# A change to a kernel

A Trainium2 kernel in raw Bass. Each change is traced through the code before it is run; then its result is given, and at the end why.

## The inputs

The reference program's inputs, by name, type and shape:

~~~text
L0_attn_a_x: float32 [16, 256, 128]
L0_attn_a_w_in: float32 [384, 128]
L0_attn_a_b_in: float32 [384]
L0_attn_a_w_out: float32 [128, 128]
L0_attn_a_b_out: float32 [128]
L0_attn_b_W_x: float32 [128, 96]
L0_attn_b_W_dt: float32 [64, 128]
L0_attn_b_b_dt: float32 [128]
L0_attn_b_A_log: float32 [128, 16]
L0_attn_b_D: float32 [128]
L0_attn_b_W_out: float32 [128, 128]
L0_attn_b_b_out: float32 [128]
L0_ffn_gate_w: float32 [128, 8]
L0_ffn_w1: float32 [8, 128, 512]
L0_ffn_w2: float32 [8, 512, 128]
~~~

## The kernel

This version passes the check below. Parts that the changes do not touch are left out, as marked.

~~~python
from contextlib import ExitStack
import concourse.bass as bass
from concourse import mybir
P = 128
F32 = mybir.dt.float32
BF16 = mybir.dt.bfloat16
F32R = mybir.dt.float32r
U32 = mybir.dt.uint32
ALU = mybir.AluOpType
ACT = mybir.ActivationFunctionType
AX = mybir.AxisListType
LN_EPS = 1e-5
SCAN_EPS = 1e-12
class Progress:
    def __init__(self, sem, events):
        self.sem, self.events, self.told = sem, events, 0
    def at(self, event, b):
        return self.sem, b * len(self.events) + (self.events.index(event) + 1)
    def done(self, event):
        assert self.events[self.told % len(self.events)] == event, (event, self.events[self.told % len(self.events)])
        self.told += 1
        return self.sem, 1
def moe_hybrid_kernel(nc, x, wqT, wkT, wvT, b_qk, b_v, woT, b_o, W_x, W_dt, b_dt, A_logT, D_skip, W_out, b_out2,
                      gate_w, w1, w2, out):
    NSEQ, L, D = x.shape
    T = L // P
    H = 16
    DH = D // H
    E, _, FF = w1.shape
    FC = FF // P
    R = W_dt.shape[0]
    N = A_logT.shape[0] // D
    SCALE = float(DH) ** -0.5
    assert D == P and T == 2 and FC == 4 and E == 8 and N == 16
    HALVES = 2 * E
    NSC = 3
    ROUNDS = T * H // 2
    CHUNKS = T * N * D // 512
    x_v = x.rearrange("b (c p) d -> b p c d", p=P)
    out_v = out.rearrange("b (c p) d -> b p c d", p=P)
    ctx = ExitStack()
    with ctx:
        def sb(name, shape, dt=F32):
            return ctx.enter_context(nc.sbuf_tensor(name, shape, dt))
        def bank(name):
            return ctx.enter_context(nc.psum_tensor(name, [P, 512], F32))
        def sem(name):
            return ctx.enter_context(nc.semaphore(name))
        ident = sb("ident", [P, P])
        upto = sb("upto", [P, P])
        after = sb("after", [P, P])
        ones = sb("ones", [P, P])
        iota8 = sb("iota8", [P, E])
        tick = sb("tick", [P, 1])
        head_mask = sb("head_mask", [P, 4])
        ln_eps = sb("ln_eps", [P, 1])
        scan_eps = sb("scan_eps", [P, 1])
        wq_s = sb("wq_s", [P, P])
        wk_s = sb("wk_s", [P, P])
        wv_s = sb("wv_s", [P, P])
        bqk_s = sb("bqk_s", [P, 2])
        bv_s = sb("bv_s", [P, P])
        wo_s = sb("wo_s", [P, P])
        bo_s = sb("bo_s", [P, P])
# ... lines 65 to 69 left out
        wout_s = sb("wout_s", [P, P])
# ... lines 71 to 84 left out
        a_rs = sb("a_rs", [P, T])
        a_xn = sb("a_xn", [P, T, P])
        a_xnT = sb("a_xnT", [P, L])
        q4 = sb("q4", [P, 4, L])
        kT = sb("kT", [P, L])
        v_s = sb("v_s", [P, T, P])
        nmx = sb("nmx", [P, T, H])
        Z = sb("Z", [P, T, H])
        rz = sb("rz", [P, T, H])
        attsum = sb("attsum", [P, T, H])
        probs = sb("probs", [P, NSC, 2, L], BF16)
        o_s = sb("o_s", [P, T, P])
        oT = sb("oT", [P, L])
        xb1 = sb("xb1", [P, T, P])
        s_st = sb("s_st", [P, T, 6])
        s_mv = sb("s_mv", [P, T, 2])
# ... lines 101 to 103 left out
        uT = sb("uT", [P, L])
        dlrT = sb("dlrT", [R, L])
        bc = sb("bc", [P, T, 2 * N])
        dpre = sb("dpre", [P, T, P])
        dneg = sb("dneg", [P, T, P])
        dexp = sb("dexp", [P, T, P])
        dlog = sb("dlog", [P, T, P])
        delta = sb("delta", [P, T, P])
        du = sb("du", [P, T, P])
        Rs = sb("Rs", [P, T, P])
        Ea = sb("Ea", [P, T, N * D])
        rr = sb("rr", [P, T, N * D])
        Pb = sb("Pb", [P, T, N * D])
        y_s = sb("y_s", [P, T, P])
        uD = sb("uD", [P, T, P])
        yD = sb("yD", [P, T, P])
        yT = sb("yT", [P, L])
        xb2 = sb("xb2", [P, T, P])
        p_st = sb("p_st", [P, T, 6])
        p_mv = sb("p_mv", [P, T, 2])
# ... lines 124 to 128 left out
        top = sb("top", [P, T, 8])
# ... lines 130 to 138 left out
        xs = sb("xs", [P, T, E, P])
# ... lines 140 to 142 left out
        hid_l = sb("hid_l", [P, 2, FC, L], F32R)
# ... lines 144 to 148 left out
        sc = [bank(f"sc_bank{n}") for n in range(NSC)]
        ma = bank("mix_bank")
        mp = bank("prep_bank")
        w_attn, w_scan, w_gate, w_w1, w_w2 = (sem(f"w_{n}") for n in ("attn", "scan", "gate", "w1", "w2"))
        c_pool, c_dve, c_act = sem("const_pool"), sem("const_dve"), sem("const_act")
        s_xin = sem("xin_loaded")
        s_out = sem("out_stored")
        rounds = range(ROUNDS)
        attn_dve = Progress(sem("attn_dve"), ["st0", "stats0", "stats1", "xn0", "xn", "q", "v"] + [f"max{r}" for r in rounds]
                            + ["rz", "attsum", "o", "x1"])
        attn_act = Progress(sem("attn_act"), ["ln", "rstd", "xnT", "k"] + [f"exp{r}" for r in rounds] + ["oT"])
        attn_pe = Progress(sem("attn_pe"), ["xnT", "qk", "v"] + [f"score{r}" for r in rounds] + ["oT", "out"])
        attn_pool = Progress(sem("attn_pool"), ["xb"])
        chunks = range(CHUNKS)
        scan_dve = Progress(sem("scan_dve"), ["st0", "stats0", "stats1", "u0", "u", "dpre", "dneg", "delta", "du", "P0", "P1", "P2", "X0", "P3",
                                              "X1", "P4", "X2", "P5", "X3", "P6", "X4", "y0", "P7", "X5", "X6", "X7", "y", "yD", "x3"])
        scan_act = Progress(sem("scan_act"), ["ln", "rstd", "uT", "dlr", "bc", "exp", "log", "R", "E0"]
                            + [f"{w}{k - (w != 'E')}" for k in range(1, CHUNKS) for w in "ELr"] + [f"L{CHUNKS - 1}", f"r{CHUNKS - 1}", "yT"])
        scan_pe = Progress(sem("scan_pe"), ["uT", "xdbl", "dpre", "R"] + [f"S{k}" for k in chunks] + ["yT", "out"])
        scan_pool = Progress(sem("scan_pool"), [f"arg{k}" for k in chunks] + ["uD", "xb"])
        prep_dve, prep_act, prep_pe, prep_pool, exp_pe, exp_act, exp_dve, fin_pe, fin_act, fin_dve = ({} for _ in range(10))
        for ly in (1, 2):
            prep_dve[ly] = Progress(sem(f"prep{ly}_dve"), ["st0", "stats0", "stats1", "xn0", "xn", "lg", "top0", "top1", "topi",
                                                           "diff", "sum", "rec", "w", "hot", "hotw", "comb"]
                                    + [f"xs{r}" for r in range(E // 2)])
            prep_act[ly] = Progress(sem(f"prep{ly}_act"), ["ln", "rstd", "xnT", "texp"] + [f"xs{r}" for r in range(E // 2)])
            prep_pe[ly] = Progress(sem(f"prep{ly}_pe"), ["xnT", "lg"] + [f"xs{r}" for r in range(E // 2)])
# ... lines 176 to 182 left out
        def has(b):
            return not isinstance(b, int) or 0 <= b < NSEQ
        def wait_latest(eng, *uses):
            for progress, event, b in uses:
                if has(b):
                    eng.wait_ge(*progress.at(event, b))
                    return
        def previous_pass(ly, b):
            return ((2, b - 2), (1, b - 1)) if ly == 1 else ((1, b + 1), (2, b - 1))
        PREP_ROUNDS = {13: 0, 14: 1, 15: 2, 16: 3}
        ROUND_HALVES = range(3, 15)
        def run(eng, phase1, phase2):
            def step(i):
                phase1(i)
                phase2(i)
            for i in range(4):
                step(i)
            with eng.Fori(4, NSEQ - 1) as i:
                step(i)
            for i in range(NSEQ - 1, NSEQ + 3):
                step(i)
        last_round = [max(r for r in rounds if r % NSC == n) for n in range(NSC)]
        last_chunk = [max(k for k in chunks if k % NSC == n) for n in range(NSC)]
        def attn_rounds(half):
            if half not in ROUND_HALVES:
                return range(0)
            n, k = len(ROUND_HALVES), half - ROUND_HALVES[0]
            return range(k * ROUNDS // n, (k + 1) * ROUNDS // n)
        def round_bank(r):
            return (mp, ma)[r % 2]
        def quarter(k):
            return k // 4, slice((k % 4) * 512, (k % 4 + 1) * 512), range((k % 4) * 4, (k % 4) * 4 + 4)
        block = ctx.enter_context(nc.Block())
        @block.sync
        def _(sp):
            def load_x(b):
                if not isinstance(b, int) or b > 0:
                    sp.wait_ge(*attn_pool.at("xb", b - 1))
                sp.dma_start(xin[:], x_v[b]).then_inc(s_xin, 16)
            def store(b):
                sp.wait_ge(*fin_dve[2].at("x", b))
                sp.dma_start(out_v[b], xo[:]).then_inc(s_out, 16)
            load_x(0)
            for dst, src in ((wq_s, wqT), (wk_s, wkT), (wv_s, wvT), (bqk_s, b_qk), (wo_s, woT)):
                sp.dma_start(dst[:], src).then_inc(w_attn, 16)
            for dst, src in ((bv_s, b_v), (bo_s, b_o)):
                sp.dma_start(dst[:], src.partition_broadcast(P)).then_inc(w_attn, 16)
            sp.dma_start(gate_s[:], gate_w).then_inc(w_gate, 16)
            sp.dma_start(w1_s.rearrange("p (e f) -> p e f", e=E), w1.rearrange("e d f -> d e f")).then_inc(w_w1, 16)
            sp.dma_start(w2_s.rearrange("p (e k d) -> p e k d", e=E, k=FC),
                         w2.rearrange("e (k f) d -> f e k d", f=P)).then_inc(w_w2, 16)
            def phase1(i):
                if has(i - 3):
                    store(i - 3)
            def phase2(i):
                if not isinstance(i, int) or i + 1 < NSEQ:
                    load_x(i + 1)
            for i in range(4):
                phase1(i)
                phase2(i)
            with sp.Fori(4, NSEQ - 1) as i:
                phase1(i)
                phase2(i)
            for i in range(NSEQ - 1, NSEQ + 3):
                phase1(i)
                phase2(i)
            sp.wait_ge(s_out, 16 * NSEQ)
        W_ATTN = 16 * 7
        W_SCAN = 16 * 7
        @block.gpsimd
        def _(pool):
            for dst, src in ((wx_s, W_x), (wdt_s, W_dt), (wout_s, W_out)):
                pool.dma_start(dst[:], src).then_inc(w_scan, 16)
            for dst, src in ((bdt_s, b_dt), (Abc, A_logT), (D_s, D_skip), (bout_s, b_out2)):
                pool.dma_start(dst[:], src.partition_broadcast(P)).then_inc(w_scan, 16)
# ... lines 258 to 274 left out
            def attn_residual(b):
# ... lines 276 to 278 left out
                pool.tensor_tensor(xb1[:], xin[:], bo_s[:].unsqueeze(1).broadcast_to([P, T, P]),
                                   ALU.add).then_inc(*attn_pool.done("xb"))
            def scan_exponents(b, k):
                c, s, _ = quarter(k)
                if k == 0:
                    pool.wait_ge(*scan_act.at("R", b))
                    pool.wait_ge(c_dve, 2)
                    wait_latest(pool, (scan_dve, "y", b - 1))
                pool.tensor_tensor(Ea[:, c, s].rearrange("p (n d) -> p n d", d=D), Rs[:, c].unsqueeze(1).broadcast_to([P, 4, D]),
                                   Abc[:, s].rearrange("p (n d) -> p n d", d=D), ALU.mult).then_inc(*scan_pool.done(f"arg{k}"))
            def scan_rest(b):
                pool.wait_ge(*scan_dve.at("u", b))
# ... lines 291 to 305 left out
            def phase1(i):
                if has(i):
                    attn_residual(i)
                if has(i - 2):
                    prep_scale(2, i - 2, 0)
                    prep_scale(2, i - 2, 1)
# ... lines 312 to 327 left out
        def _(act):
# ... lines 329 to 336 left out
            def rstd(progress, dve, b, mv, lv, rs):
                act.wait_ge(*dve.at("stats1", b))
                act.activation(lv[:], mv[:, :, 1], ACT.Ln, bias=ln_eps[:]).then_inc(*progress.done("ln"))
                act.wait_ge(*progress.at("ln", b))
                act.activation(rs[:], lv[:], ACT.Exp, scale=-0.5).then_inc(*progress.done("rstd"))
            def attn_xnT(b):
                act.wait_ge(*attn_pe.at("xnT", b))
                act.activation(a_xnT[:], ma[:, 0:L], ACT.Copy).then_inc(*attn_act.done("xnT"))
            def attn_k(b):
                act.wait_ge(*attn_dve.at("q", b))
                act.activation(kT[:], ma[:, L:2 * L], ACT.Identity, bias=bqk_s[:, 1:2]).then_inc(*attn_act.done("k"))
            def attn_exp(b, r):
                c, h = r // (H // 2), 2 * (r % (H // 2))
                act.wait_ge(*attn_dve.at(f"max{r}", b))
                act.activation(probs[:, r % NSC, 0], sc[r % NSC][:, 0:L], ACT.Exp, bias=nmx[:, c, h:h + 1],
                               accum_out=Z[:, c, h:h + 1])
                act.activation(probs[:, r % NSC, 1], sc[r % NSC][:, L:2 * L], ACT.Exp, bias=nmx[:, c, h + 1:h + 2],
                               accum_out=Z[:, c, h + 1:h + 2]).then_inc(*attn_act.done(f"exp{r}"))
            def attn_oT(b):
                act.wait_ge(*attn_pe.at("oT", b))
                act.activation(oT[:], ma[:, 0:L], ACT.Copy).then_inc(*attn_act.done("oT"))
            def scan_uT(b):
                act.wait_ge(*scan_pe.at("uT", b))
                act.activation(uT[:], ma[:, 0:L], ACT.Copy).then_inc(*scan_act.done("uT"))
            def scan_xdbl(b):
                act.wait_ge(*scan_pe.at("xdbl", b))
                act.activation(dlrT[:], ma[0:R, 0:L], ACT.Copy).then_inc(*scan_act.done("dlr"))
                act.activation(bc[:], ma[:, L:L + T * 2 * N].rearrange("p (c n) -> p c n", c=T),
                               ACT.Copy).then_inc(*scan_act.done("bc"))
            def scan_softplus(b):
                act.wait_ge(*scan_dve.at("dneg", b))
                act.activation(dexp[:], dneg[:], ACT.Exp).then_inc(*scan_act.done("exp"))
                act.wait_ge(*scan_act.at("exp", b))
                act.activation(dlog[:], dexp[:], ACT.Ln, bias=ones[:, 0:1]).then_inc(*scan_act.done("log"))
            def scan_R(b):
                act.wait_ge(*scan_pe.at("R", b))
                act.activation(Rs[:], ma[:, 0:T * P].rearrange("p (c d) -> p c d", c=T),
                               ACT.Copy).then_inc(*scan_act.done("R"))
            def scan_E(b, k):
                c, s, _ = quarter(k)
# ... lines 377 to 393 left out
                    scan_r(b, k - 1)
            def scan_yT(b):
                act.wait_ge(*scan_pe.at("yT", b))
                act.activation(yT[:], mp[:, 0:L], ACT.Copy).then_inc(*scan_act.done("yT"))
            def prep_xnT(ly, b):
                act.wait_ge(*prep_pe[ly].at("xnT", b))
                act.activation(p_xnT[:], mp[:, 0:L], ACT.Copy).then_inc(*prep_act[ly].done("xnT"))
            def prep_texp(ly, b):
                act.wait_ge(*prep_dve[ly].at("diff", b))
                act.activation(texp[:], tdiff[:], ACT.Exp).then_inc(*prep_act[ly].done("texp"))
            def prep_xsT(ly, b, r):
                act.wait_ge(*prep_pe[ly].at(f"xs{r}", b))
                wait_latest(act, *((exp_pe[l], f"h{2 * r + 1}1", n) for l, n in previous_pass(ly, b)))
                act.activation(xsT_h[:, 2 * r:2 * r + 2, :], round_bank(r)[:].rearrange("p (e t) -> p e t", e=2),
                               ACT.Copy).then_inc(*prep_act[ly].done(f"xs{r}"))
# ... lines 409 to 415 left out
            def phase1(i):
                for half in range(HALVES + 1):
                    if half % 2 == 1 and has(i - 1):
                        hidden(1, i - 1, half // 2, 1)
                    if half == 0 and has(i - 3):
                        fin_acc(2, i - 3)
                    if half <= 1 and has(i - 2):
                        scan_exps(i - 2, 7 + half)
                    if half == 0 and has(i):
                        if isinstance(i, int) and i == 0:
                            rstd(attn_act, attn_dve, 0, a_mv, a_lv, a_rs)
                        attn_xnT(i)
                    if half == 2 and has(i):
                        attn_k(i)
                    if half == 5 and has(i - 2):
                        scan_yT(i - 2)
                    if half == 7 and has(i - 2):
                        rstd(prep_act[2], prep_dve[2], i - 2, p_mv, p_lv, p_rs)
                    if half == 8 and has(i - 2):
                        prep_xnT(2, i - 2)
                    if half == 10 and has(i - 2):
                        prep_texp(2, i - 2)
                    if half in PREP_ROUNDS and has(i - 2):
                        prep_xsT(2, i - 2, PREP_ROUNDS[half])
                    if has(i):
                        for r in attn_rounds(half - 1):
                            attn_exp(i, r)
                    if half % 2 == 0 and half < HALVES and has(i - 1):
                        hidden(1, i - 1, half // 2, 0)
# ... lines 445 to 477 left out
        @block.vector
        def _(dve):
            dve.wait_ge(c_pool, 6 + E + 3)
            dve.tensor_reduce(head_mask[:], ident[:].rearrange("p (g j d) -> p j g d", j=4, d=DH), AX.XY,
                              ALU.add).then_inc(c_dve, 1)
            dve.wait_ge(c_act, 1)
            dve.tensor_scalar(Abc[:], Abc[:], -1.0, None, ALU.mult).then_inc(c_dve, 1)
            dve.wait_ge(c_dve, 1)
            dve.tensor_scalar(head_mask[:], head_mask[:], SCALE, None, ALU.mult).then_inc(c_dve, 1)
            dve.wait_ge(c_dve, 3)
            dve.wait_ge(w_attn, W_ATTN)
            dve.wait_ge(w_scan, W_SCAN)
            dve.wait_ge(c_act, 2)
            dve.tensor_tensor(w1_l[:], w1_s, w1_h[:].bitcast(F32), ALU.subtract).then_inc(c_dve, 1)
            dve.wait_ge(c_act, 3)
            dve.tensor_tensor(w2_l[:], w2_s, w2_h[:].bitcast(F32), ALU.subtract).then_inc(c_dve, 1)
            def stats(progress, b, src, st, mv):
                dve.bn_stats(st[:, 0, :], src[:, 0, :])
# ... lines 496 to 500 left out
            def normalise(progress, act_progress, b, src, mv, rs, dst, events):
                dve.wait_ge(*act_progress.at("rstd", b))
                for c in range(T):
                    dve.tensor_scalar(dst[:, c, :], src[:, c, :], mv[:, c, 0:1], rs[:, c:c + 1], ALU.subtract,
                                      ALU.mult).then_inc(*progress.done(events[c]))
            def attn_stats(b):
                dve.wait_ge(s_xin, 16 * (b + 1))
                stats(attn_dve, b, xin, a_st, a_mv)
            def attn_norm(b):
                normalise(attn_dve, attn_act, b, xin, a_mv, a_rs, a_xn, ("xn0", "xn"))
            def attn_q(b):
                dve.wait_ge(*attn_pe.at("qk", b))
                for j in range(4):
                    last = dve.tensor_scalar(q4[:, j, :], ma[:, 0:L], bqk_s[:, 0:1], head_mask[:, j:j + 1], ALU.add, ALU.mult)
                last.then_inc(*attn_dve.done("q"))
            def attn_v(b):
                dve.wait_ge(*attn_pe.at("v", b))
                dve.tensor_tensor(v_s[:], ma[:, 0:T * P].rearrange("p (c d) -> p c d", c=T),
                                  bv_s[:].unsqueeze(1).broadcast_to([P, T, P]), ALU.add).then_inc(*attn_dve.done("v"))
            def attn_max(b, r):
                c, h = r // (H // 2), 2 * (r % (H // 2))
                dve.wait_ge(*attn_pe.at(f"score{r}", b))
                dve.tensor_reduce(nmx[:, c, h:h + 2], sc[r % NSC][:].rearrange("p (h m) -> p h m", h=2), AX.X, ALU.max,
                                  negate=True).then_inc(*attn_dve.done(f"max{r}"))
            def attn_out(b):
                dve.wait_ge(*attn_act.at(f"exp{ROUNDS - 1}", b))
                dve.reciprocal(rz[:], Z[:]).then_inc(*attn_dve.done("rz"))
                dve.wait_ge(*attn_dve.at("rz", b))
                dve.tensor_tensor(attsum[:], Z[:], rz[:], ALU.mult).then_inc(*attn_dve.done("attsum"))
                dve.wait_ge(*attn_dve.at("attsum", b))
                dve.tensor_tensor(o_s[:].rearrange("p c (h d) -> p (c h) d", d=DH), v_s[:].rearrange("p c (h d) -> p (c h) d", d=DH),
                                  attsum[:].rearrange("p c h -> p (c h)").unsqueeze(2).broadcast_to([P, T * H, DH]),
                                  ALU.mult).then_inc(*attn_dve.done("o"))
            def attn_add(b):
                dve.wait_ge(*attn_pe.at("out", b))
                wait_latest(dve, (fin_dve[1], "x", b - 1))
                dve.wait_ge(*attn_pool.at("xb", b))
# ... lines 538 to 544 left out
            def scan_dpre(b):
# ... lines 546 to 549 left out
                dve.scalar_tensor_tensor(out=dneg[:], in0=dpre[:], scalar=-1.0, in1=dpre[:], op0=ALU.mult,
                                         op1=ALU.min).then_inc(*scan_dve.done("dneg"))
            def scan_delta(b):
                dve.wait_ge(*scan_act.at("log", b))
                dve.scalar_tensor_tensor(out=delta[:], in0=dpre[:], scalar=0.0, in1=dlog[:], op0=ALU.max,
                                         op1=ALU.add).then_inc(*scan_dve.done("delta"))
                dve.wait_ge(*scan_dve.at("delta", b))
                dve.tensor_tensor(du[:], delta[:], u_s[:], ALU.mult).then_inc(*scan_dve.done("du"))
            def scan_inputs(b, k):
                c, _, states = quarter(k)
# ... lines 560 to 576 left out
            def scan_y(b, c):
                dve.wait_ge(*scan_dve.at(f"X{4 * c + 3}", b))
                dve.tensor_reduce(y_s[:, c, :], Ea[:, c].rearrange("p (n d) -> p d n", n=N), AX.X,
                                  ALU.add).then_inc(*scan_dve.done("y" if c else "y0"))
            def scan_skip(b):
                dve.wait_ge(*scan_pool.at("uD", b))
                dve.wait_ge(*scan_dve.at("y", b))
                dve.tensor_tensor(yD[:], y_s[:], uD[:], ALU.add).then_inc(*scan_dve.done("yD"))
            def scan_add(b):
                dve.wait_ge(*scan_pe.at("out", b))
                wait_latest(dve, (fin_dve[2], "x", b - 1))
                dve.wait_ge(*scan_pool.at("xb", b))
                dve.tensor_tensor(x3[:], mp[:, 0:T * P].rearrange("p (c d) -> p c d", c=T), xb2[:],
# ... lines 590 to 653 left out
            def phase1(i):
                for half in range(HALVES + 1):
# ... lines 656 to 663 left out
                        scan_weigh(i - 2, 5 + half)
                    if half == 1 and has(i - 3):
                        fin_add(2, i - 3)
                    if half == 1 and has(i):
                        attn_q(i)
                    if half == 3 and has(i):
                        attn_v(i)
                    if half == 3 and has(i - 2):
                        scan_y(i - 2, 1)
# ... lines 673 to 730 left out
        def _(pe):
# ... lines 732 to 735 left out
            def transposes(dst, src, progress, event):
                for c in range(T):
                    last = pe.transpose(dst[:, c * P:(c + 1) * P], src[:, c, :], ident[:])
                last.then_inc(*progress.done(event))
            def token_products(dst, srcT, w, progress, event):
                for c in range(T):
                    last = pe.matmul(dst[:, c * P:(c + 1) * P], srcT[:, c * P:(c + 1) * P], w[:], start=True, stop=True)
                last.then_inc(*progress.done(event))
            def attn_xnT(b):
                wait_latest(pe, (prep_dve[1], f"xs{E // 2 - 1}", b - 1))
                pe.wait_ge(*attn_dve.at("xn", b))
                transposes(ma, a_xn, attn_pe, "xnT")
            def attn_qk(b):
                pe.wait_ge(*attn_act.at("xnT", b))
                pe.matmul(ma[:, 0:L], wq_s[:], a_xnT[:], start=True, stop=True)
                pe.matmul(ma[:, L:2 * L], wk_s[:], a_xnT[:], start=True, stop=True).then_inc(*attn_pe.done("qk"))
            def attn_v(b):
                pe.wait_ge(*attn_act.at("k", b))
                token_products(ma, a_xnT, wv_s, attn_pe, "v")
            def attn_score(b, r):
                c, h = r // (H // 2), 2 * (r % (H // 2))
                if r == 0:
                    pe.wait_ge(*attn_act.at("k", b))
                if r >= NSC:
                    pe.wait_ge(*attn_act.at(f"exp{r - NSC}", b))
                else:
                    wait_latest(pe, (scan_dve, f"X{last_chunk[r]}", b - 2), (attn_act, f"exp{last_round[r]}", b - 1))
                g = slice(32 * (h // 4), 32 * (h // 4) + 32)
                for n in range(2):
                    last = pe.matmul(sc[r % NSC][:, n * L:(n + 1) * L], q4[g, h % 4 + n, c * P:(c + 1) * P], kT[g, :],
                                     start=True, stop=True)
                last.then_inc(*attn_pe.done(f"score{r}"))
            def attn_oT(b):
                wait_latest(pe, (prep_dve[2], f"xs{E // 2 - 1}", b - 2), (attn_dve, "v", b))
                pe.wait_ge(*attn_dve.at("o", b))
                transposes(ma, o_s, attn_pe, "oT")
            def attn_proj(b):
                wait_latest(pe, (fin_dve[1], "x", b - 1))
                pe.wait_ge(*attn_act.at("oT", b))
                token_products(mp, oT, wo_s, attn_pe, "out")
            def scan_uT(b):
                wait_latest(pe, (attn_act, "oT", b + 1), (prep_dve[2], f"xs{E // 2 - 1}", b - 1))
                pe.wait_ge(*scan_dve.at("u", b))
                transposes(ma, u_s, scan_pe, "uT")
# ... lines 780 to 794 left out
            def scan_sums(b, k):
# ... lines 796 to 801 left out
                if c == 1:
                    pe.matmul(sc[k % NSC][:], ones[:], Pb[:, 0, s], start=True, stop=False)
                pe.matmul(sc[k % NSC][:], upto[:], Pb[:, c, s], start=(c == 0), stop=True).then_inc(*scan_pe.done(f"S{k}"))
            def scan_yT(b):
                wait_latest(pe, (fin_dve[2], "x", b - 1), (prep_dve[1], f"xs{E // 2 - 2}", b + 1))
                pe.wait_ge(*scan_dve.at("yD", b))
                transposes(mp, yD, scan_pe, "yT")
            def scan_proj(b):
                pe.wait_ge(*scan_act.at("yT", b))
                token_products(mp, yT, wout_s, scan_pe, "out")
            def prep_xnT(ly, b):
                pe.wait_ge(*prep_dve[ly].at("xn", b))
                transposes(mp, p_xn, prep_pe[ly], "xnT")
            def prep_logits(ly, b):
# ... lines 816 to 874 left out
                    expert_down(ly, b, half // 2 - 1)
            def phase1(i):
                if isinstance(i, int) and i == 1:
                    pe.wait_ge(c_dve, 5)
                for half in range(HALVES):
                    if half < 2 and has(i - 2):
                        scan_sums(i - 2, 6 + half)
                    if half == 1 and has(i - 3):
                        fin_t(2, i - 3)
                    if half == 0 and has(i):
                        attn_xnT(i)
                    if half == 1 and has(i):
                        attn_qk(i)
                    if half == 3 and has(i):
                        attn_v(i)
                    if half == 5 and has(i - 2):
                        scan_yT(i - 2)
                    if half == 6 and has(i - 2):
                        scan_proj(i - 2)
                    if half == 8 and has(i - 2):
                        prep_xnT(2, i - 2)
                    if half == 9 and has(i - 2):
                        prep_logits(2, i - 2)
                    if half in PREP_ROUNDS and has(i - 2):
                        prep_xsT(2, i - 2, PREP_ROUNDS[half])
                    if has(i):
                        for r in attn_rounds(half):
                            attn_score(i, r)
                    if has(i - 1):
                        experts(1, i - 1, half)
                if has(i - 1):
                    expert_down(1, i - 1, E - 1)
                if has(i - 2):
                    prep_xsT(2, i - 2, E // 2 - 1)
# ... lines 909 to 936 left out
                if has(i):
                    prep_xsT(1, i, E // 2 - 1)
            run(pe, phase1, phase2)
_DRAM = ["x", "wqT", "wkT", "wvT", "b_qk", "b_v", "woT", "b_o", "W_x", "W_dt", "b_dt", "A_logT", "D", "W_out", "b_out",
         "gate_w", "w1", "w2"]
def kernel(**inputs):
    import numpy as _np
# ... lines 944 to 947 left out
    D = a["L0_attn_a_x"].shape[-1]
    H = 16
    w_in = a["L0_attn_a_w_in"].reshape(H, 3, D // H, D)
    b_in = a["L0_attn_a_b_in"].reshape(H, 3, D // H)
    host = {
        "x": a["L0_attn_a_x"],
        "wqT": w_in[:, 0].reshape(D, D).T, "wkT": w_in[:, 1].reshape(D, D).T, "wvT": w_in[:, 2].reshape(D, D).T,
        "b_qk": b_in[:, 0:2].transpose(0, 2, 1).reshape(D, 2), "b_v": b_in[:, 2].reshape(D),
        "woT": a["L0_attn_a_w_out"].T, "b_o": a["L0_attn_a_b_out"],
        "W_x": a["L0_attn_b_W_x"], "W_dt": a["L0_attn_b_W_dt"], "b_dt": a["L0_attn_b_b_dt"],
        "A_logT": a["L0_attn_b_A_log"].T.reshape(-1), "D": a["L0_attn_b_D"],
# ... lines 959 to 963 left out
    for name in _DRAM:
        v = _np.ascontiguousarray(host[name])
        arrays[f"in_{name}"] = v
        args.append(nc.dram_tensor(f"in_{name}", v.shape, _mybir.dt.from_np(v.dtype), kind="ExternalInput").ap())
    shape = a["L0_attn_a_x"].shape
    args.append(nc.dram_tensor("out_0", shape, F32, kind="ExternalOutput").ap())
# ... lines 970 to 973 left out
~~~

## The check

Each version is built for the chip and then run in the instruction-level simulator with its race detector on. The run must end, and the outputs must be finite and agree with the reference within bounds. A version can fail by a data race, a semaphore race, a deadlock, NaN or inf, wrong values, a read of memory that it has not written, or a refusal by the build. The simulator fills memory that was never written with NaN and refuses most reads of bytes that still belong to an earlier tile.

## Change 1, to the kernel above

~~~diff
--- before.py
+++ after.py
@@ -20,7 +20,7 @@
         assert self.events[self.told % len(self.events)] == event, (event, self.events[self.told % len(self.events)])
         self.told += 1
         return self.sem, 1
-def moe_hybrid_kernel(nc, x, wqT, wkT, wvT, b_qk, b_v, woT, b_o, W_x, W_dt, b_dt, A_logT, D_skip, W_out, b_out2,
+def moe_hybrid_kernel(nc, x, wqkT, wvT, b_qk, b_v, woT, b_o, W_x, W_dt, b_dt, A_logT, D_skip, W_out, b_out2,
                       gate_w, w1, w2, out):
     NSEQ, L, D = x.shape
     T = L // P
@@ -34,7 +34,9 @@
     assert D == P and T == 2 and FC == 4 and E == 8 and N == 16
     HALVES = 2 * E
     NSC = 3
-    ROUNDS = T * H // 2
+    ROUNDS = H
+    HG = 4
+    LOW_COPY = (2, 1)
     CHUNKS = T * N * D // 512
     x_v = x.rearrange("b (c p) d -> b p c d", p=P)
     out_v = out.rearrange("b (c p) d -> b p c d", p=P)
@@ -52,13 +54,13 @@
         ones = sb("ones", [P, P])
         iota8 = sb("iota8", [P, E])
         tick = sb("tick", [P, 1])
-        head_mask = sb("head_mask", [P, 4])
+        copy_rows = sb("copy_rows", [P, 4])
         ln_eps = sb("ln_eps", [P, 1])
         scan_eps = sb("scan_eps", [P, 1])
-        wq_s = sb("wq_s", [P, P])
-        wk_s = sb("wk_s", [P, P])
+        wqk_s = sb("wqk_s", [P, HG, 2, P])
         wv_s = sb("wv_s", [P, P])
-        bqk_s = sb("bqk_s", [P, 2])
+        bqk_s = sb("bqk_s", [P, HG, 2])
+        bqk_m = sb("bqk_m", [P, HG, 2])
         bv_s = sb("bv_s", [P, P])
         wo_s = sb("wo_s", [P, P])
         bo_s = sb("bo_s", [P, P])
@@ -85,16 +87,13 @@
         a_rs = sb("a_rs", [P, T])
         a_xn = sb("a_xn", [P, T, P])
         a_xnT = sb("a_xnT", [P, L])
-        q4 = sb("q4", [P, 4, L])
-        kT = sb("kT", [P, L])
+        qk = sb("qk", [P, HG, 2, L], F32R)
         v_s = sb("v_s", [P, T, P])
         nmx = sb("nmx", [P, T, H])
         Z = sb("Z", [P, T, H])
         rz = sb("rz", [P, T, H])
         attsum = sb("attsum", [P, T, H])
-        probs = sb("probs", [P, NSC, 2, L], BF16)
-        o_s = sb("o_s", [P, T, P])
-        oT = sb("oT", [P, L])
+        probs = sb("probs", [P, NSC, T, L], BF16)
         xb1 = sb("xb1", [P, T, P])
         s_st = sb("s_st", [P, T, 6])
         s_mv = sb("s_mv", [P, T, 2])
@@ -106,8 +105,6 @@
         bc = sb("bc", [P, T, 2 * N])
         dpre = sb("dpre", [P, T, P])
         dneg = sb("dneg", [P, T, P])
-        dexp = sb("dexp", [P, T, P])
-        dlog = sb("dlog", [P, T, P])
         delta = sb("delta", [P, T, P])
         du = sb("du", [P, T, P])
         Rs = sb("Rs", [P, T, P])
@@ -116,8 +113,6 @@
         Pb = sb("Pb", [P, T, N * D])
         y_s = sb("y_s", [P, T, P])
         uD = sb("uD", [P, T, P])
-        yD = sb("yD", [P, T, P])
-        yT = sb("yT", [P, L])
         xb2 = sb("xb2", [P, T, P])
         p_st = sb("p_st", [P, T, 6])
         p_mv = sb("p_mv", [P, T, 2])
@@ -154,10 +149,27 @@
         s_xin = sem("xin_loaded")
         s_out = sem("out_stored")
         rounds = range(ROUNDS)
-        attn_dve = Progress(sem("attn_dve"), ["st0", "stats0", "stats1", "xn0", "xn", "q", "v"] + [f"max{r}" for r in rounds]
+        GROUP_HALVES = range(1, 1 + HG)
+        V_HALF = 5
+        ROUND_HALVES = range(3, 15)
+        def attn_rounds(half):
+            if half not in ROUND_HALVES:
+                return range(0)
+            n, k = len(ROUND_HALVES), half - ROUND_HALVES[0]
+            return range(k * ROUNDS // n, (k + 1) * ROUNDS // n)
+        def in_halves(group, v, score, later=0):
+            events = []
+            for half in range(HALVES + 1):
+                if half in GROUP_HALVES:
+                    events.append(f"{group}{half - 1}")
+                if half == V_HALF and v:
+                    events.append(v)
+                events += [f"{score}{r}" for r in attn_rounds(half - later)]
+            return events
+        attn_dve = Progress(sem("attn_dve"), ["st0", "stats0", "stats1", "xn0", "xn"] + in_halves("qk", "v", "max")
                             + ["rz", "attsum", "o", "x1"])
-        attn_act = Progress(sem("attn_act"), ["ln", "rstd", "xnT", "k"] + [f"exp{r}" for r in rounds] + ["oT"])
-        attn_pe = Progress(sem("attn_pe"), ["xnT", "qk", "v"] + [f"score{r}" for r in rounds] + ["oT", "out"])
+        attn_act = Progress(sem("attn_act"), ["ln", "rstd", "xnT"] + in_halves("qk", None, "exp", 1) + ["oT"])
+        attn_pe = Progress(sem("attn_pe"), ["xnT"] + in_halves("qk", "v", "score") + ["oT", "out"])
         attn_pool = Progress(sem("attn_pool"), ["xb"])
         chunks = range(CHUNKS)
         scan_dve = Progress(sem("scan_dve"), ["st0", "stats0", "stats1", "u0", "u", "dpre", "dneg", "delta", "du", "P0", "P1", "P2", "X0", "P3",
@@ -190,7 +202,6 @@
         def previous_pass(ly, b):
             return ((2, b - 2), (1, b - 1)) if ly == 1 else ((1, b + 1), (2, b - 1))
         PREP_ROUNDS = {13: 0, 14: 1, 15: 2, 16: 3}
-        ROUND_HALVES = range(3, 15)
         def run(eng, phase1, phase2):
             def step(i):
                 phase1(i)
@@ -203,13 +214,10 @@
                 step(i)
         last_round = [max(r for r in rounds if r % NSC == n) for n in range(NSC)]
         last_chunk = [max(k for k in chunks if k % NSC == n) for n in range(NSC)]
-        def attn_rounds(half):
-            if half not in ROUND_HALVES:
-                return range(0)
-            n, k = len(ROUND_HALVES), half - ROUND_HALVES[0]
-            return range(k * ROUNDS // n, (k + 1) * ROUNDS // n)
         def round_bank(r):
             return (mp, ma)[r % 2]
+        def qk_bank(g):
+            return (ma, mp)[g % 2]
         def quarter(k):
             return k // 4, slice((k % 4) * 512, (k % 4 + 1) * 512), range((k % 4) * 4, (k % 4) * 4 + 4)
         block = ctx.enter_context(nc.Block())
@@ -223,7 +231,7 @@
                 sp.wait_ge(*fin_dve[2].at("x", b))
                 sp.dma_start(out_v[b], xo[:]).then_inc(s_out, 16)
             load_x(0)
-            for dst, src in ((wq_s, wqT), (wk_s, wkT), (wv_s, wvT), (bqk_s, b_qk), (wo_s, woT)):
+            for dst, src in ((wqk_s, wqkT), (wv_s, wvT), (bqk_s, b_qk), (wo_s, woT)):
                 sp.dma_start(dst[:], src).then_inc(w_attn, 16)
             for dst, src in ((bv_s, b_v), (bo_s, b_o)):
                 sp.dma_start(dst[:], src.partition_broadcast(P)).then_inc(w_attn, 16)
@@ -247,7 +255,7 @@
                 phase1(i)
                 phase2(i)
             sp.wait_ge(s_out, 16 * NSEQ)
-        W_ATTN = 16 * 7
+        W_ATTN = 16 * 6
         W_SCAN = 16 * 7
         @block.gpsimd
         def _(pool):
@@ -282,7 +290,7 @@
                 c, s, _ = quarter(k)
                 if k == 0:
                     pool.wait_ge(*scan_act.at("R", b))
-                    pool.wait_ge(c_dve, 2)
+                    pool.wait_ge(c_dve, 6)
                     wait_latest(pool, (scan_dve, "y", b - 1))
                 pool.tensor_tensor(Ea[:, c, s].rearrange("p (n d) -> p n d", d=D), Rs[:, c].unsqueeze(1).broadcast_to([P, 4, D]),
                                    Abc[:, s].rearrange("p (n d) -> p n d", d=D), ALU.mult).then_inc(*scan_pool.done(f"arg{k}"))
@@ -342,19 +350,23 @@
             def attn_xnT(b):
                 act.wait_ge(*attn_pe.at("xnT", b))
                 act.activation(a_xnT[:], ma[:, 0:L], ACT.Copy).then_inc(*attn_act.done("xnT"))
-            def attn_k(b):
-                act.wait_ge(*attn_dve.at("q", b))
-                act.activation(kT[:], ma[:, L:2 * L], ACT.Identity, bias=bqk_s[:, 1:2]).then_inc(*attn_act.done("k"))
+            def attn_qk(b, g):
+                act.wait_ge(*attn_pe.at(f"qk{g}", b))
+                if g == 0:
+                    act.wait_ge(c_dve, 5)
+                for n in range(2):
+                    last = act.activation(qk[:, g, n, :], qk_bank(g)[:, n * L:(n + 1) * L], ACT.Identity, bias=bqk_m[:, g, n:n + 1],
+                                          scale=copy_rows[:, LOW_COPY[n]:LOW_COPY[n] + 1])
+                last.then_inc(*attn_act.done(f"qk{g}"))
             def attn_exp(b, r):
-                c, h = r // (H // 2), 2 * (r % (H // 2))
                 act.wait_ge(*attn_dve.at(f"max{r}", b))
-                act.activation(probs[:, r % NSC, 0], sc[r % NSC][:, 0:L], ACT.Exp, bias=nmx[:, c, h:h + 1],
-                               accum_out=Z[:, c, h:h + 1])
-                act.activation(probs[:, r % NSC, 1], sc[r % NSC][:, L:2 * L], ACT.Exp, bias=nmx[:, c, h + 1:h + 2],
-                               accum_out=Z[:, c, h + 1:h + 2]).then_inc(*attn_act.done(f"exp{r}"))
+                for c in range(T):
+                    last = act.activation(probs[:, r % NSC, c], sc[r % NSC][:, c * L:(c + 1) * L], ACT.Exp, bias=nmx[:, c, r:r + 1],
+                                          accum_out=Z[:, c, r:r + 1])
+                last.then_inc(*attn_act.done(f"exp{r}"))
             def attn_oT(b):
                 act.wait_ge(*attn_pe.at("oT", b))
-                act.activation(oT[:], ma[:, 0:L], ACT.Copy).then_inc(*attn_act.done("oT"))
+                act.activation(a_xnT[:], ma[:, 0:L], ACT.Copy).then_inc(*attn_act.done("oT"))
             def scan_uT(b):
                 act.wait_ge(*scan_pe.at("uT", b))
                 act.activation(uT[:], ma[:, 0:L], ACT.Copy).then_inc(*scan_act.done("uT"))
@@ -365,9 +377,9 @@
                                ACT.Copy).then_inc(*scan_act.done("bc"))
             def scan_softplus(b):
                 act.wait_ge(*scan_dve.at("dneg", b))
-                act.activation(dexp[:], dneg[:], ACT.Exp).then_inc(*scan_act.done("exp"))
+                act.activation(dneg[:], dneg[:], ACT.Exp).then_inc(*scan_act.done("exp"))
                 act.wait_ge(*scan_act.at("exp", b))
-                act.activation(dlog[:], dexp[:], ACT.Ln, bias=ones[:, 0:1]).then_inc(*scan_act.done("log"))
+                act.activation(dneg[:], dneg[:], ACT.Ln, bias=ones[:, 0:1]).then_inc(*scan_act.done("log"))
             def scan_R(b):
                 act.wait_ge(*scan_pe.at("R", b))
                 act.activation(Rs[:], ma[:, 0:T * P].rearrange("p (c d) -> p c d", c=T),
@@ -394,7 +406,7 @@
                     scan_r(b, k - 1)
             def scan_yT(b):
                 act.wait_ge(*scan_pe.at("yT", b))
-                act.activation(yT[:], mp[:, 0:L], ACT.Copy).then_inc(*scan_act.done("yT"))
+                act.activation(uT[:], mp[:, 0:L], ACT.Copy).then_inc(*scan_act.done("yT"))
             def prep_xnT(ly, b):
                 act.wait_ge(*prep_pe[ly].at("xnT", b))
                 act.activation(p_xnT[:], mp[:, 0:L], ACT.Copy).then_inc(*prep_act[ly].done("xnT"))
@@ -425,8 +437,8 @@
                         if isinstance(i, int) and i == 0:
                             rstd(attn_act, attn_dve, 0, a_mv, a_lv, a_rs)
                         attn_xnT(i)
-                    if half == 2 and has(i):
-                        attn_k(i)
+                    if half in GROUP_HALVES and has(i):
+                        attn_qk(i, half - 1)
                     if half == 5 and has(i - 2):
                         scan_yT(i - 2)
                     if half == 7 and has(i - 2):
@@ -478,14 +490,18 @@
         @block.vector
         def _(dve):
             dve.wait_ge(c_pool, 6 + E + 3)
-            dve.tensor_reduce(head_mask[:], ident[:].rearrange("p (g j d) -> p j g d", j=4, d=DH), AX.XY,
+            dve.tensor_reduce(copy_rows[:], ident[:].rearrange("p (j r d) -> p r j d", j=HG, d=DH), AX.XY,
                               ALU.add).then_inc(c_dve, 1)
+            dve.wait_ge(w_attn, W_ATTN)
+            dve.tensor_scalar(wqk_s[:, :, 0, :], wqk_s[:, :, 0, :], SCALE, None, ALU.mult).then_inc(c_dve, 1)
+            dve.tensor_scalar(bqk_s[:, :, 0], bqk_s[:, :, 0], SCALE, None, ALU.mult).then_inc(c_dve, 1)
+            dve.wait_ge(c_dve, 3)
+            for n in range(2):
+                r = LOW_COPY[n]
+                dve.tensor_scalar(bqk_m[:, :, n], bqk_s[:, :, n], copy_rows[:, r:r + 1], None, ALU.mult).then_inc(c_dve, 1)
             dve.wait_ge(c_act, 1)
             dve.tensor_scalar(Abc[:], Abc[:], -1.0, None, ALU.mult).then_inc(c_dve, 1)
-            dve.wait_ge(c_dve, 1)
-            dve.tensor_scalar(head_mask[:], head_mask[:], SCALE, None, ALU.mult).then_inc(c_dve, 1)
-            dve.wait_ge(c_dve, 3)
-            dve.wait_ge(w_attn, W_ATTN)
+            dve.wait_ge(c_dve, 6)
             dve.wait_ge(w_scan, W_SCAN)
             dve.wait_ge(c_act, 2)
             dve.tensor_tensor(w1_l[:], w1_s, w1_h[:].bitcast(F32), ALU.subtract).then_inc(c_dve, 1)
@@ -508,19 +524,20 @@
                 stats(attn_dve, b, xin, a_st, a_mv)
             def attn_norm(b):
                 normalise(attn_dve, attn_act, b, xin, a_mv, a_rs, a_xn, ("xn0", "xn"))
-            def attn_q(b):
-                dve.wait_ge(*attn_pe.at("qk", b))
-                for j in range(4):
-                    last = dve.tensor_scalar(q4[:, j, :], ma[:, 0:L], bqk_s[:, 0:1], head_mask[:, j:j + 1], ALU.add, ALU.mult)
-                last.then_inc(*attn_dve.done("q"))
+            def attn_qk(b, g):
+                dve.wait_ge(*attn_act.at(f"qk{g}", b))
+                for n in range(2):
+                    last = dve.scalar_tensor_tensor(out=qk[:, g, n, :], in0=qk_bank(g)[:, n * L:(n + 1) * L],
+                                                    scalar=bqk_s[:, g, n:n + 1], in1=qk[:, g, n, :].bitcast(F32), op0=ALU.add,
+                                                    op1=ALU.subtract)
+                last.then_inc(*attn_dve.done(f"qk{g}"))
             def attn_v(b):
                 dve.wait_ge(*attn_pe.at("v", b))
                 dve.tensor_tensor(v_s[:], ma[:, 0:T * P].rearrange("p (c d) -> p c d", c=T),
                                   bv_s[:].unsqueeze(1).broadcast_to([P, T, P]), ALU.add).then_inc(*attn_dve.done("v"))
             def attn_max(b, r):
-                c, h = r // (H // 2), 2 * (r % (H // 2))
                 dve.wait_ge(*attn_pe.at(f"score{r}", b))
-                dve.tensor_reduce(nmx[:, c, h:h + 2], sc[r % NSC][:].rearrange("p (h m) -> p h m", h=2), AX.X, ALU.max,
+                dve.tensor_reduce(nmx[:, :, r], sc[r % NSC][:].rearrange("p (c m) -> p c m", c=T), AX.X, ALU.max,
                                   negate=True).then_inc(*attn_dve.done(f"max{r}"))
             def attn_out(b):
                 dve.wait_ge(*attn_act.at(f"exp{ROUNDS - 1}", b))
@@ -528,7 +545,7 @@
                 dve.wait_ge(*attn_dve.at("rz", b))
                 dve.tensor_tensor(attsum[:], Z[:], rz[:], ALU.mult).then_inc(*attn_dve.done("attsum"))
                 dve.wait_ge(*attn_dve.at("attsum", b))
-                dve.tensor_tensor(o_s[:].rearrange("p c (h d) -> p (c h) d", d=DH), v_s[:].rearrange("p c (h d) -> p (c h) d", d=DH),
+                dve.tensor_tensor(v_s[:].rearrange("p c (h d) -> p (c h) d", d=DH), v_s[:].rearrange("p c (h d) -> p (c h) d", d=DH),
                                   attsum[:].rearrange("p c h -> p (c h)").unsqueeze(2).broadcast_to([P, T * H, DH]),
                                   ALU.mult).then_inc(*attn_dve.done("o"))
             def attn_add(b):
@@ -551,7 +568,7 @@
                                          op1=ALU.min).then_inc(*scan_dve.done("dneg"))
             def scan_delta(b):
                 dve.wait_ge(*scan_act.at("log", b))
-                dve.scalar_tensor_tensor(out=delta[:], in0=dpre[:], scalar=0.0, in1=dlog[:], op0=ALU.max,
+                dve.scalar_tensor_tensor(out=delta[:], in0=dpre[:], scalar=0.0, in1=dneg[:], op0=ALU.max,
                                          op1=ALU.add).then_inc(*scan_dve.done("delta"))
                 dve.wait_ge(*scan_dve.at("delta", b))
                 dve.tensor_tensor(du[:], delta[:], u_s[:], ALU.mult).then_inc(*scan_dve.done("du"))
@@ -581,7 +598,7 @@
             def scan_skip(b):
                 dve.wait_ge(*scan_pool.at("uD", b))
                 dve.wait_ge(*scan_dve.at("y", b))
-                dve.tensor_tensor(yD[:], y_s[:], uD[:], ALU.add).then_inc(*scan_dve.done("yD"))
+                dve.tensor_tensor(y_s[:], y_s[:], uD[:], ALU.add).then_inc(*scan_dve.done("yD"))
             def scan_add(b):
                 dve.wait_ge(*scan_pe.at("out", b))
                 wait_latest(dve, (fin_dve[2], "x", b - 1))
@@ -664,9 +681,9 @@
                         scan_weigh(i - 2, 5 + half)
                     if half == 1 and has(i - 3):
                         fin_add(2, i - 3)
-                    if half == 1 and has(i):
-                        attn_q(i)
-                    if half == 3 and has(i):
+                    if half in GROUP_HALVES and has(i):
+                        attn_qk(i, half - 1)
+                    if half == V_HALF and has(i):
                         attn_v(i)
                     if half == 3 and has(i - 2):
                         scan_y(i - 2, 1)
@@ -745,34 +762,40 @@
                 wait_latest(pe, (prep_dve[1], f"xs{E // 2 - 1}", b - 1))
                 pe.wait_ge(*attn_dve.at("xn", b))
                 transposes(ma, a_xn, attn_pe, "xnT")
-            def attn_qk(b):
-                pe.wait_ge(*attn_act.at("xnT", b))
-                pe.matmul(ma[:, 0:L], wq_s[:], a_xnT[:], start=True, stop=True)
-                pe.matmul(ma[:, L:2 * L], wk_s[:], a_xnT[:], start=True, stop=True).then_inc(*attn_pe.done("qk"))
+            def attn_qk(b, g):
+                if g == 0:
+                    pe.wait_ge(*attn_act.at("xnT", b))
+                elif g == 1:
+                    wait_latest(pe, (fin_dve[2], "x", b - 3), (prep_dve[1], f"xs{E // 2 - 2}", b - 1))
+                else:
+                    pe.wait_ge(*attn_dve.at(f"qk{g - 2}", b))
+                for n in range(2):
+                    last = pe.matmul(qk_bank(g)[:, n * L:(n + 1) * L], wqk_s[:, g, n, :], a_xnT[:], start=True, stop=True)
+                last.then_inc(*attn_pe.done(f"qk{g}"))
             def attn_v(b):
-                pe.wait_ge(*attn_act.at("k", b))
+                pe.wait_ge(*attn_dve.at(f"qk{HG - 2}", b))
                 token_products(ma, a_xnT, wv_s, attn_pe, "v")
             def attn_score(b, r):
-                c, h = r // (H // 2), 2 * (r % (H // 2))
-                if r == 0:
-                    pe.wait_ge(*attn_act.at("k", b))
+                g, j = r // HG, r % HG
+                if j == 0:
+                    pe.wait_ge(*attn_dve.at(f"qk{g}", b))
                 if r >= NSC:
                     pe.wait_ge(*attn_act.at(f"exp{r - NSC}", b))
                 else:
                     wait_latest(pe, (scan_dve, f"X{last_chunk[r]}", b - 2), (attn_act, f"exp{last_round[r]}", b - 1))
-                g = slice(32 * (h // 4), 32 * (h // 4) + 32)
-                for n in range(2):
-                    last = pe.matmul(sc[r % NSC][:, n * L:(n + 1) * L], q4[g, h % 4 + n, c * P:(c + 1) * P], kT[g, :],
+                rows = slice(32 * j, 32 * j + 3 * DH)
+                for c in range(T):
+                    last = pe.matmul(sc[r % NSC][:, c * L:(c + 1) * L], qk[rows, g, 0, c * P:(c + 1) * P], qk[rows, g, 1, :],
                                      start=True, stop=True)
                 last.then_inc(*attn_pe.done(f"score{r}"))
             def attn_oT(b):
                 wait_latest(pe, (prep_dve[2], f"xs{E // 2 - 1}", b - 2), (attn_dve, "v", b))
                 pe.wait_ge(*attn_dve.at("o", b))
-                transposes(ma, o_s, attn_pe, "oT")
+                transposes(ma, v_s, attn_pe, "oT")
             def attn_proj(b):
                 wait_latest(pe, (fin_dve[1], "x", b - 1))
                 pe.wait_ge(*attn_act.at("oT", b))
-                token_products(mp, oT, wo_s, attn_pe, "out")
+                token_products(mp, a_xnT, wo_s, attn_pe, "out")
             def scan_uT(b):
                 wait_latest(pe, (attn_act, "oT", b + 1), (prep_dve[2], f"xs{E // 2 - 1}", b - 1))
                 pe.wait_ge(*scan_dve.at("u", b))
@@ -803,12 +826,13 @@
                     pe.matmul(sc[k % NSC][:], ones[:], Pb[:, 0, s], start=True, stop=False)
                 pe.matmul(sc[k % NSC][:], upto[:], Pb[:, c, s], start=(c == 0), stop=True).then_inc(*scan_pe.done(f"S{k}"))
             def scan_yT(b):
-                wait_latest(pe, (fin_dve[2], "x", b - 1), (prep_dve[1], f"xs{E // 2 - 2}", b + 1))
+                wait_latest(pe, (attn_dve, f"qk{HG - 1}", b + 2), (fin_dve[2], "x", b - 1),
+                            (prep_dve[1], f"xs{E // 2 - 2}", b + 1))
                 pe.wait_ge(*scan_dve.at("yD", b))
-                transposes(mp, yD, scan_pe, "yT")
+                transposes(mp, y_s, scan_pe, "yT")
             def scan_proj(b):
                 pe.wait_ge(*scan_act.at("yT", b))
-                token_products(mp, yT, wout_s, scan_pe, "out")
+                token_products(mp, uT, wout_s, scan_pe, "out")
             def prep_xnT(ly, b):
                 pe.wait_ge(*prep_dve[ly].at("xn", b))
                 transposes(mp, p_xn, prep_pe[ly], "xnT")
@@ -875,7 +899,7 @@
                     expert_down(ly, b, half // 2 - 1)
             def phase1(i):
                 if isinstance(i, int) and i == 1:
-                    pe.wait_ge(c_dve, 5)
+                    pe.wait_ge(c_dve, 8)
                 for half in range(HALVES):
                     if half < 2 and has(i - 2):
                         scan_sums(i - 2, 6 + half)
@@ -883,9 +907,9 @@
                         fin_t(2, i - 3)
                     if half == 0 and has(i):
                         attn_xnT(i)
-                    if half == 1 and has(i):
-                        attn_qk(i)
-                    if half == 3 and has(i):
+                    if half in GROUP_HALVES and has(i):
+                        attn_qk(i, half - 1)
+                    if half == V_HALF and has(i):
                         attn_v(i)
                     if half == 5 and has(i - 2):
                         scan_yT(i - 2)
@@ -937,7 +961,7 @@
                 if has(i):
                     prep_xsT(1, i, E // 2 - 1)
             run(pe, phase1, phase2)
-_DRAM = ["x", "wqT", "wkT", "wvT", "b_qk", "b_v", "woT", "b_o", "W_x", "W_dt", "b_dt", "A_logT", "D", "W_out", "b_out",
+_DRAM = ["x", "wqkT", "wvT", "b_qk", "b_v", "woT", "b_o", "W_x", "W_dt", "b_dt", "A_logT", "D", "W_out", "b_out",
          "gate_w", "w1", "w2"]
 def kernel(**inputs):
     import numpy as _np
@@ -949,10 +973,18 @@
     H = 16
     w_in = a["L0_attn_a_w_in"].reshape(H, 3, D // H, D)
     b_in = a["L0_attn_a_b_in"].reshape(H, 3, D // H)
+    def head_rows(w):
+        dh = D // H
+        g = w.reshape(4, 4, 2, dh, w.shape[-1]).transpose(0, 2, 1, 3, 4)
+        rows = _np.zeros(g.shape[:3] + (4 * dh, w.shape[-1]), w.dtype)
+        for copy in range(3):
+            rows[:, :, :, copy * dh:(copy + 1) * dh] = g
+        return rows
     host = {
         "x": a["L0_attn_a_x"],
-        "wqT": w_in[:, 0].reshape(D, D).T, "wkT": w_in[:, 1].reshape(D, D).T, "wvT": w_in[:, 2].reshape(D, D).T,
-        "b_qk": b_in[:, 0:2].transpose(0, 2, 1).reshape(D, 2), "b_v": b_in[:, 2].reshape(D),
+        "wqkT": head_rows(w_in[:, 0:2]).transpose(4, 0, 1, 2, 3).reshape(D, 4, 2, D),
+        "wvT": w_in[:, 2].reshape(D, D).T,
+        "b_qk": head_rows(b_in[:, 0:2, :, None])[..., 0].transpose(2, 3, 0, 1).reshape(D, 4, 2), "b_v": b_in[:, 2].reshape(D),
         "woT": a["L0_attn_a_w_out"].T, "b_o": a["L0_attn_a_b_out"],
         "W_x": a["L0_attn_b_W_x"], "W_dt": a["L0_attn_b_W_dt"], "b_dt": a["L0_attn_b_b_dt"],
         "A_logT": a["L0_attn_b_A_log"].T.reshape(-1), "D": a["L0_attn_b_D"],
~~~

### Trace

1. The hunks, in order.
- Signature: `wqT`, `wkT` become `wqkT`. `ROUNDS = H` = 16 (before: 2*16//2 = 16). `HG = 4`, `LOW_COPY = (2, 1)`.
- SBUF: `head_mask`→`copy_rows`; `wq_s`, `wk_s`→`wqk_s [P,4,2,128]`; `bqk_s` grows, `bqk_m` is new; `q4`, `kT`→`qk` F32R; `o_s`, `oT`, `dexp`, `dlog`, `yD`, `yT` go.
- Events: `in_halves` places `qk0..3`, `v`, scores, maxima and exps by half.
- `qk_bank`: ma, mp, ma, mp. `W_ATTN` 16*6. `c_dve` waits become 5, 6, 8.
- ACT: `attn_qk` writes `qk`; `attn_oT` writes `a_xnT`; softplus runs in place in `dneg`; `scan_yT` writes `uT`.
- DVE: new prologue, `attn_qk`, in-place `v_s` and `y_s`.
- PE: four qk groups, `v` at half 5, scores over 24 rows, a new wait in `scan_yT`.
- Host: `head_rows` packs heads in three copies.

2. Host layout. (16,2,8,128) becomes (g,j,2,8,D), then (g,2,j,8,D), then rows (4,2,4,32,D). The transpose gives (D,g,2,j,32) and reshapes to (128,4,2,128). The bias gives (j,32,g,2), reshaped to (128,4,2). Partition 32j+8·copy+d holds head 4g+j, and copy 3 is zero. Head r uses `g, j = r // HG, r % HG`: consistent.

3. Does the split compute the right product? `copy_rows[p, r]` sums the identity over j and d, so it is 1 where p's copy is r. ACT writes the rounded value on the low copy and 0 elsewhere, since scale is the mask and `bqk_m` the masked bias. DVE then computes (psum + bias) − that: the residue on the low copy, the rounded full value elsewhere. Queries hold (hi, hi, lo), keys (hi, lo, hi). `rows = slice(32 * j, 32 * j + 3 * DH)` sums hi·hi + hi·lo + lo·hi. In addition `attsum` is Z·(1/Z), so small score errors hardly reach the output.

4. Operand legality. DVE's `scalar_tensor_tensor` has one tensor from PSUM and one from SBUF; the Trainium skill's PSUM page permits at most one PSUM tensor input. Its output overlays in1 element for element. ACT's bias and scale are [P,1]. The score operands both start at 32j, are F32R written by ACT and DVE as F32R, and write 256 fp32 columns, 1 KiB, in one bank. Successive rounds use different `sc` banks, so different row tiles never share a bank unordered: r waits `exp{r-3}`.

5. Prologue count. `w_attn`: 4 + 2 DMAs = 96 = `W_ATTN`. `c_dve`: `copy_rows` 1, weight scale 2, bias scale 3, wait 3, `bqk_m` 4 and 5, `Abc` 6, wait 6, `w1_l` 7, `w2_l` 8. ACT waits 5 (`bqk_m`), Pool 6 (`Abc`), PE 8. Does PE see scaled `wqk_s`? `attn_xnT` waits DVE's `xn` of b = 0, which DVE issues after `wait_ge(c_dve, 6)`. Closed. Preamble waits on ACT and PE are left out.

6. Event order. `attn_rounds`: half 3 → r0, 4 → r1, 5 → r2, r3, 6 → r4, … 14 → r15. PE at half 5 issues `v`, `scan_yT`, then scores 2 and 3; the list says v, score2, score3. ACT at half 4 issues qk3 then exp0; the list (later=1) agrees. DVE does qk before `v`; its max loop is left out.

7. Bank ma. `xnT` → ACT copy → qk0 (waits `xnT`) → ACT, then DVE → qk2 (waits DVE `qk0`) → `v` (waits DVE `qk2`). DVE's read follows ACT's by `attn_act.at(f"qk{g}")`, so the two never collide in a bank.

8. Bank mp, the new use in halves 2 and 4. Could an older reader still be there? qk1 waits `fin_dve[2]` "x" of b−3, or for early b `prep_dve[1]` xs2 of b−1. That is the pair `scan_yT` used before (its b−1 and b+1 with i = b+2). At i=0 neither exists and nothing has used mp. qk3 waits DVE `qk1`. `scan_yT(i-2)` at half 5 now waits DVE `qk3` of b+2 = i; in the tail it falls back to `fin_dve`. Closed by `(attn_dve, f"qk{HG - 1}", b + 2)`.

9. Deadlock at a middle i. PE half 1 qk0 needs ACT `xnT` of half 0. PE half 2 qk1 needs DVE `fin_add` of half 1, printed ahead of `attn_qk` there. PE half 3 qk2 needs DVE qk0 (half 1); half 4 qk3 needs DVE qk1 (half 2); half 5 `v` needs qk2 (half 3), and `scan_yT` needs qk3 (half 4). Score r3 in half 5 needs exp0, ACT half 4. ACT's `hidden` at the start of half 5 may need PE's half 5; everything that PE needs came from ACT halves ≤ 4. No cycle in the printed lines; `hidden` and `experts` are partly left out.

10. Reused `a_xnT`: ACT overwrites after PE `oT`, later in the PE count than every qk and `v`. MATMULs complete in program order by the Trainium skill's TensorE page, so the old reads are over. The next `xnT` write waits PE `xnT` of b+1, counted after `out` of b. Closed.

11. Reused `v_s`: the in-place multiply waits `attsum`, later than `v`. PE reads it for `oT`; the next `attn_v` waits PE `v` of b+1. Closed similarly.

12. Reused `y_s`: is y0 of b+1 able to overwrite what PE still transposes? `x3` of b precedes it in DVE's event list, and `scan_add` waited `scan_pe` "out", later than `yT`. So the read is over.

13. Reused `uT`: ACT's second write waits PE `yT`, after `xdbl` in the same list; `scan_proj` waits ACT `yT`; the next first write waits PE `uT` of b+1, after `out` of b. `dneg`: Ln waits "exp", delta waits "log", and the next DVE write follows delta, whose completion `du` waits for.

14. `qk` across sequences: ACT rewrites group g after PE `qk{g}` of b+1, counted after all scores of b. Scores of a group wait DVE `qk{g}` at j = 0. `Z` and `nmx`: exp0 of b+1 waits max0, which follows DVE's reads in `attn_out`; max0 follows the wait on exp15 of b.

15. Space per partition: removed 1024+4096+1024+1024+1024+2048+2048 = 12288 bytes; added 4096+8192 = 12288, plus about 56 bytes of biases. The full total cannot be formed; growth is small.

16. Weighing: no printed line leaves an access unordered, a value unwritten or a wait unmet. The riskiest new access is PE's qk groups in mp, closed by the waits on `fin_dve[2]`/`prep_dve[1]` and by the new `qk3` wait in `scan_yT`. Remaining risk lies in left-out lines and in the builder's view of F32R on 24 rows. The forecast is a pass.

Verdict before the run: it passes the check (chance of passing: 84 in 100).

### Result

The version passed the check.

## Why change 1 passed

A near version was refused by the build:

~~~text
AssertionError: ran out of SBUF while allocating tensor hid_l (dt.float32r[128, 2, 4, 256]); need 8192B, have 3936B (base=225408, top=229344)
  line 1014, in kernel: moe_hybrid_kernel(nc, *args)
  line 144, in moe_hybrid_kernel: hid_l = sb("hid_l", [P, 2, FC, L], F32R)
  line 46, in sb: return ctx.enter_context(nc.sbuf_tensor(name, shape, dt))
~~~

From that version to this one (the hunks that bear on the fault; 5 others are left out):

~~~diff
--- before.py
+++ after.py
@@ -94,7 +94,5 @@
         rz = sb("rz", [P, T, H])
         attsum = sb("attsum", [P, T, H])
-        probs = sb("probs", [P, NSC, 2, L], BF16)
-        o_s = sb("o_s", [P, T, P])
-        oT = sb("oT", [P, L])
+        probs = sb("probs", [P, NSC, T, L], BF16)
         xb1 = sb("xb1", [P, T, P])
         s_st = sb("s_st", [P, T, 6])
@@ -108,6 +106,4 @@
         dpre = sb("dpre", [P, T, P])
         dneg = sb("dneg", [P, T, P])
-        dexp = sb("dexp", [P, T, P])
-        dlog = sb("dlog", [P, T, P])
         delta = sb("delta", [P, T, P])
         du = sb("du", [P, T, P])
@@ -118,6 +114,4 @@
         y_s = sb("y_s", [P, T, P])
         uD = sb("uD", [P, T, P])
-        yD = sb("yD", [P, T, P])
-        yT = sb("yT", [P, L])
         xb2 = sb("xb2", [P, T, P])
         p_st = sb("p_st", [P, T, 6])
@@ -368,14 +360,12 @@
                 last.then_inc(*attn_act.done(f"qk{g}"))
             def attn_exp(b, r):
-                g, j, c = round_heads(r)
-                h = g * HG + j
                 act.wait_ge(*attn_dve.at(f"max{r}", b))
-                act.activation(probs[:, r % NSC, 0], sc[r % NSC][:, 0:L], ACT.Exp, bias=nmx[:, c, h:h + 1],
-                               accum_out=Z[:, c, h:h + 1])
-                act.activation(probs[:, r % NSC, 1], sc[r % NSC][:, L:2 * L], ACT.Exp, bias=nmx[:, c, h + 1:h + 2],
-                               accum_out=Z[:, c, h + 1:h + 2]).then_inc(*attn_act.done(f"exp{r}"))
+                for c in range(T):
+                    last = act.activation(probs[:, r % NSC, c], sc[r % NSC][:, c * L:(c + 1) * L], ACT.Exp, bias=nmx[:, c, r:r + 1],
+                                          accum_out=Z[:, c, r:r + 1])
+                last.then_inc(*attn_act.done(f"exp{r}"))
             def attn_oT(b):
                 act.wait_ge(*attn_pe.at("oT", b))
-                act.activation(oT[:], ma[:, 0:L], ACT.Copy).then_inc(*attn_act.done("oT"))
+                act.activation(a_xnT[:], ma[:, 0:L], ACT.Copy).then_inc(*attn_act.done("oT"))
             def scan_uT(b):
                 act.wait_ge(*scan_pe.at("uT", b))
@@ -388,7 +378,7 @@
             def scan_softplus(b):
                 act.wait_ge(*scan_dve.at("dneg", b))
-                act.activation(dexp[:], dneg[:], ACT.Exp).then_inc(*scan_act.done("exp"))
+                act.activation(dneg[:], dneg[:], ACT.Exp).then_inc(*scan_act.done("exp"))
                 act.wait_ge(*scan_act.at("exp", b))
-                act.activation(dlog[:], dexp[:], ACT.Ln, bias=ones[:, 0:1]).then_inc(*scan_act.done("log"))
+                act.activation(dneg[:], dneg[:], ACT.Ln, bias=ones[:, 0:1]).then_inc(*scan_act.done("log"))
             def scan_R(b):
                 act.wait_ge(*scan_pe.at("R", b))
@@ -417,5 +407,5 @@
             def scan_yT(b):
                 act.wait_ge(*scan_pe.at("yT", b))
-                act.activation(yT[:], mp[:, 0:L], ACT.Copy).then_inc(*scan_act.done("yT"))
+                act.activation(uT[:], mp[:, 0:L], ACT.Copy).then_inc(*scan_act.done("yT"))
             def prep_xnT(ly, b):
                 act.wait_ge(*prep_pe[ly].at("xnT", b))
@@ -558,5 +546,5 @@
                 dve.tensor_tensor(attsum[:], Z[:], rz[:], ALU.mult).then_inc(*attn_dve.done("attsum"))
                 dve.wait_ge(*attn_dve.at("attsum", b))
-                dve.tensor_tensor(o_s[:].rearrange("p c (h d) -> p (c h) d", d=DH), v_s[:].rearrange("p c (h d) -> p (c h) d", d=DH),
+                dve.tensor_tensor(v_s[:].rearrange("p c (h d) -> p (c h) d", d=DH), v_s[:].rearrange("p c (h d) -> p (c h) d", d=DH),
                                   attsum[:].rearrange("p c h -> p (c h)").unsqueeze(2).broadcast_to([P, T * H, DH]),
                                   ALU.mult).then_inc(*attn_dve.done("o"))
@@ -581,5 +569,5 @@
             def scan_delta(b):
                 dve.wait_ge(*scan_act.at("log", b))
-                dve.scalar_tensor_tensor(out=delta[:], in0=dpre[:], scalar=0.0, in1=dlog[:], op0=ALU.max,
+                dve.scalar_tensor_tensor(out=delta[:], in0=dpre[:], scalar=0.0, in1=dneg[:], op0=ALU.max,
                                          op1=ALU.add).then_inc(*scan_dve.done("delta"))
                 dve.wait_ge(*scan_dve.at("delta", b))
@@ -611,5 +599,5 @@
                 dve.wait_ge(*scan_pool.at("uD", b))
                 dve.wait_ge(*scan_dve.at("y", b))
-                dve.tensor_tensor(yD[:], y_s[:], uD[:], ALU.add).then_inc(*scan_dve.done("yD"))
+                dve.tensor_tensor(y_s[:], y_s[:], uD[:], ALU.add).then_inc(*scan_dve.done("yD"))
             def scan_add(b):
                 dve.wait_ge(*scan_pe.at("out", b))
@@ -804,9 +792,9 @@
                 wait_latest(pe, (prep_dve[2], f"xs{E // 2 - 1}", b - 2), (attn_dve, "v", b))
                 pe.wait_ge(*attn_dve.at("o", b))
-                transposes(ma, o_s, attn_pe, "oT")
+                transposes(ma, v_s, attn_pe, "oT")
             def attn_proj(b):
                 wait_latest(pe, (fin_dve[1], "x", b - 1))
                 pe.wait_ge(*attn_act.at("oT", b))
-                token_products(mp, oT, wo_s, attn_pe, "out")
+                token_products(mp, a_xnT, wo_s, attn_pe, "out")
             def scan_uT(b):
                 wait_latest(pe, (attn_act, "oT", b + 1), (prep_dve[2], f"xs{E // 2 - 1}", b - 1))
@@ -842,8 +830,8 @@
                             (prep_dve[1], f"xs{E // 2 - 2}", b + 1))
                 pe.wait_ge(*scan_dve.at("yD", b))
-                transposes(mp, yD, scan_pe, "yT")
+                transposes(mp, y_s, scan_pe, "yT")
             def scan_proj(b):
                 pe.wait_ge(*scan_act.at("yT", b))
-                token_products(mp, yT, wout_s, scan_pe, "out")
+                token_products(mp, uT, wout_s, scan_pe, "out")
             def prep_xnT(ly, b):
                 pe.wait_ge(*prep_dve[ly].at("xn", b))
~~~

It could most easily have broken on SBUF space. The added `wqk_s` (4096 bytes per partition) and `qk` (8192) come to 12288. Dropping `wq_s`, `wk_s`, `q4` and `kT` frees only 6144. The other 6144 come from six 1024-byte tensors: `o_s`, `oT`, `dexp`, `dlog`, `yD`, `yT`.

The near version still declared those six, all before `hid_l`, and the build stopped there: "need 8192B, have 3936B". It was 4256 bytes short. Without the six, the same arithmetic gives 3936 + 6144 = 10080 bytes at `hid_l`, if the allocator adds no padding. The rule that decides the near version is the message's own capacity check.

Removing the tensors means reusing live buffers, and the code's waits keep that right. `a_xnT` takes the oT copy only after `act.wait_ge(*attn_pe.at("oT", b))`, and `oT` stands after every `qk` and `v` in the PE list. `v_s` is scaled in place after `attsum`. `uT` is rewritten after PE `yT`, which follows `xdbl`. `dneg` passes through the "exp" and "log" waits. `y_s` is summed in place after "y", and PE waits for "yD". The pass agrees with these orders.

On a chip. No chip run of this version is shown, and a pass in the simulator leaves that open.

The trace in hindsight. The forecast was right. Step 15 weighs the risk that the near version met: its sum of 12288 bytes removed against 12288 added plus 56 recounts correctly. It left the full total open, and the pass settles that. Steps 10 to 13 close the buffer reuse that pays for it.

Step 6 is false in one place: "14 → r15". For half 14, k = 11 and `range(k * ROUNDS // n, (k + 1) * ROUNDS // n)` is range(14, 16), so that half carries r14 and r15. The event order still agrees, because every list takes its rounds from the same function.

Steps 5 and 9 left the engine preambles, `hidden` and `experts` open. For this check the pass settles those, and the doubt over F32R on 24 rows.

To carry over. When a change adds large SBUF tensors and pays for them by folding temporaries into live buffers, sum the bytes added and freed, then for each reused buffer find the wait that puts the new write after the last old read.
